# A change to a kernel

A Trainium2 kernel in raw Bass. Each change is traced through the code before it is run; then its result is given, and at the end why.

## The inputs

From the reference program:

~~~python
kernel_name = 'mk_xattn_ffn_d1_seqx_r8_af38a8'
~~~

The reference program's inputs, by name, type and shape:

~~~text
x: float32 [16, 256, 128]
ctx_1024: float32 [16, 1601, 128]
L0_xattn_q_w: float32 [128, 128]
L0_xattn_q_b: float32 [128]
L0_xattn_k_w: float32 [128, 128]
L0_xattn_k_b: float32 [128]
L0_xattn_v_w: float32 [128, 128]
L0_xattn_v_b: float32 [128]
L0_xattn_o_w: float32 [128, 128]
L0_xattn_o_b: float32 [128]
L0_ffn_router_w: float32 [8, 128]
L0_ffn_w1: float32 [8, 128, 512]
L0_ffn_w2: float32 [8, 512, 128]
~~~

## The kernel

This version passes the check below. Parts that the changes do not touch are left out, as marked.

~~~python
from contextlib import ExitStack
import numpy as np
import concourse.bass as bass
from concourse import mybir
F32 = mybir.dt.float32
F32R = mybir.dt.float32r
BF16 = mybir.dt.bfloat16
I32 = mybir.dt.int32
ALU = mybir.AluOpType
ACT = mybir.ActivationFunctionType
AX = mybir.AxisListType.X
P = 128
BATCHES = 16
TOKENS = 256
CONTEXT = 1601
DIM = 128
HEADS = 16
HD = DIM // HEADS
BLOCK = 64
TILES = TOKENS // P
GROUPS = HEADS // 4
UNITS = GROUPS * TILES
EXPERTS = 8
HIDDEN = 512
ALL = BATCHES * TOKENS
CAPACITY = int(1.25 * ALL * 2 / EXPERTS) + 1
QUEUE = 1344
INIT_P = 64
INIT_R = QUEUE // INIT_P
USED = 1284
ROW = DIM + 2
EPS = 1e-5
MASKED = -1e30
FAR = float(1 << 20)
PARTS = 3
PAIRS = 6
FLAG_ROW = PAIRS * HD
MAX_ROWS = FLAG_ROW + 1
CONST_ROWS = P - FLAG_ROW
KEY_TILE = [0, 0, 1, 2]
CHUNKS = [512, 512, USED - 1024]
FC = HIDDEN // P
IDENT, COSQ, SINQ, COSK, SINK = 0, P, P + TOKENS, P + 2 * TOKENS, P + 3 * TOKENS
DESC8 = P + 4 * TOKENS
LIMIT = DESC8 + 16
START = LIMIT + 8
TOK = START + 8
CONSTS = TOK + 2
WQ, WQR, WK, WKR, WV, WO, WR = (n * DIM for n in range(7))
WEIGHTS = WR + EXPERTS
def build(nc, x, ctx_in, weights, col_bias, row_bias, consts, consts16, q_rows, k_rows, w1, w2, out):
    scr = nc.dram_tensor("parts_scratch", [BATCHES, 2, PARTS, P, TOKENS], BF16).ap()
    scr_m = nc.dram_tensor("maxima_scratch", [2, 2, 2, 16 * P], BF16).ap()
    queues = nc.dram_tensor("queues", [EXPERTS * QUEUE, ROW], F32).ap()
    es = ExitStack()
    with es:
        def sb(name, shape, dt=F32):
            return es.enter_context(nc.sbuf_tensor(name, shape, dt))
        def two(name, shape, dt=F32):
            return [sb(f"{name}{n}", shape, dt) for n in range(2)]
        def sem(name):
            return es.enter_context(nc.semaphore(name))
        bank = [es.enter_context(nc.psum_tensor(f"bank{n}", [P, 512], F32)) for n in range(8)]
# ... lines 64 to 79 left out
        rstd1 = sb("rstd1", [P, TILES])
        xcT = two("xcT", [P, 2 * TOKENS])
        straight = sb("straight", [P, 2, TOKENS])
        turned = sb("turned", [P, 2, TOKENS])
        qk = sb("qk", [P, 2, TOKENS])
        rest = sb("rest", [P, 2, TOKENS])
        parts = sb("parts", [P, PARTS, 2, TOKENS], BF16)
        v_sb = two("v_sb", [P, 3, HEADS, 32])
        maxima = two("maxima", [P, HEADS, TILES])
        max_parts = two("max_parts", [P, 2, 8, TILES], BF16)
        maxT = two("maxT", [2 * 8 * TILES, P], BF16)
        probs = two("probs", [P, 512])
        csb = two("csb", [P, GROUPS, TOKENS])
        recip = two("recip", [P, HEADS])
        ctxn = sb("ctxn", [P, TILES, DIM])
        ctxT = sb("ctxT", [P, TOKENS])
        xres = two("xres", [P, TILES, DIM])
        x1 = two("x1", [P, TILES, DIM])
        stats2 = sb("stats2", [P, TILES, 6])
        mv2 = sb("mv2", [P, TILES, 2])
        var2 = sb("var2", [P, TILES])
        rstd2 = sb("rstd2", [P, TILES])
        rows = two("rows", [P, 2, TILES, ROW])
        base = two("base", [P, TILES, DIM])
        xn2T = sb("xn2T", [P, TOKENS])
        top = sb("top", [P, 2, TILES])
# ... lines 106 to 109 left out
        weighed = sb("weighed", [P, TILES, EXPERTS])
        best = sb("best", [P, 2, TILES])
        logits2 = sb("logits2", [P, TILES, EXPERTS])
        chosen = sb("chosen", [P, 2, TILES, EXPERTS])
        both16 = sb("both16", [P, TILES, EXPERTS], BF16)
        place = sb("place", [P, TILES, EXPERTS])
        over = sb("over", [P, TILES, EXPERTS])
        place2 = sb("place2", [P, TILES, EXPERTS])
        picked = sb("picked", [P, 2, TILES, EXPERTS])
        index = two("index", [P, 2 * TILES], I32)
        empty = sb("empty", [INIT_P, INIT_R, ROW])
        xs = two("xs", [P, 11, ROW])
        w1raw = two("w1raw", [P, HIDDEN])
        w2raw = two("w2raw", [P, FC, DIM])
        w1p = two("w1p", [P, 2, HIDDEN], F32R)
        w2p = two("w2p", [P, 2, FC, DIM], F32R)
        xTp = two("xTp", [P, 2, 512], F32R)
        yT = two("yT", [P, 512])
        ys = two("ys", [P, 4, DIM])
        with ExitStack() as packs:
            def pack_buffers(name, shape):
                return [packs.enter_context(nc.sbuf_tensor(f"{name}{n}", shape, BF16)) for n in range(2)]
            q_pack = pack_buffers("q_pack", [P, HEADS, TOKENS])
            k_pack = pack_buffers("k_pack", [P, 2, HEADS, TOKENS])
        hid = two("hid", [P, FC, 512])
        hidp = two("hidp", [P, 2, FC, 512], F32R)
        S = {}
        for name in """consts_in x_in c_in init_made init_out dump_out v_ones counted half_set
            stats1_s mv1_s var1_s rstd1_s xn1_s xt_mm xct_s q_mm k_mm roped_q roped_k qk_s part1 rest_s part2 part3
            scr_w packed0 packed1 a_mm max_s mparts mt_mm mt_s mscr_w m_packed0 m_packed1 v_mm v_s b_mm prob_s pv_mm csb_s
            ct_mm rec_s norm_s ctxt_mm ctxt_s y_mm xr_in xrb_s x1_s stats2_s mv2_s var2_s rstd2_s xn2_s
            rowcopy_s base_s tok_s base_out0 base_out1 xn2t_mm xn2t_s logit_mm top_s exp_gate gate_s both_s prefix_mm ranked
            router router_psum past_dve past_pool past_sp scattered0 scattered1
            xs_in w_in w_hi w_lo xt2_mm xt_hi xt_lo up_mm silu_s h_hi h_lo down_mm yt_s yt_mm ys_s added0 added1 added2""".split():
            S[name] = sem(name)
        block = es.enter_context(nc.Block())
        def after(eng, name, per, batch, n=None):
            n = per if n is None else n
            if isinstance(batch, int):
                if batch >= BATCHES:
                    batch, n = BATCHES - 1, per
                if batch * per + n <= 0:
                    return
            eng.wait_ge(S[name], batch * per + n)
        def after_same(eng, name, per, par, pair, ahead):
            n = pair + (par + ahead) // 2
            if not isinstance(n, int) or n >= 0:
                eng.wait_ge(S[f"{name}{(par + ahead) % 2}"], n * per + per)
        CONST_LOADS = 11 * 16
        def apart(eng, name):
            eng.sem_inc(S[name], 1)
        def on(batch):
            return not isinstance(batch, int) or 0 <= batch < BATCHES
        FIRST, LOOP, END, LAST = -4, 2, 12, 18
        def steps(eng, body):
            for k in range(FIRST, LOOP):
                body(k, k % 2, k // 2)
            with eng.Fori(0, (END - LOOP) // 2) as n:
                body(n * 2 + LOOP, 0, n + LOOP // 2)
                body(n * 2 + (LOOP + 1), 1, n + LOOP // 2)
            for k in range(END, LAST):
                body(k, k % 2, k // 2)
        EX_LOOP, EX_END = 1, 7
        def experts(eng, body):
            body(0, 0)
            with eng.Fori(0, (EX_END - EX_LOOP) // 2) as n:
                body(n * 2 + EX_LOOP, 1)
                body(n * 2 + (EX_LOOP + 1), 0)
            body(7, 1)
        NCH = len(CHUNKS)
        def chunk_done(eng, name, per, e, c, n=None):
            n = per if n is None else n
            v = (e * NCH + c) * per + n
            if isinstance(e, int) and v <= 0:
                return
            eng.wait_ge(S[name], v)
        def added_all(eng, e):
            for c in range(NCH):
                eng.wait_ge(S[f"added{c}"], e * (16 * len(tiles_of(c))))
        def tiles_of(c):
            return [(4 * c + t, t * P, min(P, CHUNKS[c] - t * P)) for t in range(-(-CHUNKS[c] // P))]
        @block.sync
        def _(sp):
            def load_x(j, par):
                if not on(j):
                    return
                after(sp, "xn1_s", 2, j - 2)
                apart(sp, "past_sp")
                after(sp, "stats1_s", 2, j - 1)
                apart(sp, "past_sp")
                sp.dma_start(xin[par][:], x[j, :, :].rearrange("(t p) c -> p t c", p=P)).then_inc(S["x_in"], 16)
            def load_context(j, par):
                if not on(j):
                    return
                after(sp, "xt_mm", 1, j - 1)
                apart(sp, "past_sp")
                sp.dma_start(cin[par][:], ctx_in[j, 0:TOKENS, :].rearrange("(t p) c -> p t c", p=P)).then_inc(S["c_in"], 16)
# ... lines 207 to 211 left out
            sp.dma_start(cbias[:], col_bias).then_inc(S["consts_in"], 16)
            sp.dma_start(rbias[:], row_bias.unsqueeze(0).to_broadcast([P, 2, DIM])).then_inc(S["consts_in"], 16)
            for n in range(2):
                sp.dma_start(q_pack[n][FLAG_ROW:P, :, :],
                             q_rows.unsqueeze(1).to_broadcast([CONST_ROWS, HEADS, TOKENS])).then_inc(S["consts_in"], 16)
                for v in range(2):
                    sp.dma_start(k_pack[n][FLAG_ROW:P, v, :, :],
                                 k_rows[:, v, :].unsqueeze(1).to_broadcast([CONST_ROWS, HEADS, TOKENS])
                                 ).then_inc(S["consts_in"], 16)
            def pack(j, par, half):
# ... lines 222 to 237 left out
                sp.dma_start(q_pack[par][MAX_ROWS:MAX_ROWS + 2, hs, :],
                             q_rows[1:3, :].unsqueeze(1).to_broadcast([2, 8, TOKENS])).then_inc(S[f"packed{half}"], 16)
                for v in range(2):
                    r0 = 0
                    for run in (3, 2, 1):
                        sp.dma_start(k_pack[par][r0:r0 + run * HD, v, hs, :].rearrange("p h t -> p (h t)"),
                                     src[1, 0:run, :, cs].rearrange("n d f -> (n d) f")).then_inc(S[f"packed{half}"], 16)
                        r0 += run * HD
            def pack_maxima(j, par, half):
                if not on(j):
                    return
                after(sp, "mt_s", 2, j, half + 1)
                apart(sp, "past_sp")
                after(sp, f"m_packed{half}", 16, j - 2)
                sp.dma_start(scr_m[par, half].rearrange("s (r q) -> (s r) q", q=P), maxT[half][:]).then_inc(S["mscr_w"], 16)
                after(sp, "mscr_w", 32, j, 16 * half + 16)
                sp.dma_start(q_pack[par][MAX_ROWS:MAX_ROWS + 2, 8 * half:8 * half + 8, :].rearrange("p h t -> p (h t)"),
                             scr_m[par, half]).then_inc(S[f"m_packed{half}"], 16)
            def body(k, par, pair):
                if not (isinstance(k, int) and k == FIRST):
                    load_x(k + 4, par)
                if on(k - 1):
                    after(sp, "x1_s", 1, k - 3)
                    apart(sp, "past_sp")
                    after(sp, "xrb_s", 1, k - 2)
                    sp.dma_start(xres[1 - par][:], x[k - 1, :, :].rearrange("(t p) c -> p t c", p=P)).then_inc(S["xr_in"], 16)
# ... lines 264 to 268 left out
                if on(k - 2):
                    after(sp, "base_s", 1, k - 2)
                    sp.dma_start(out[bass.ds((k - 2) * TOKENS, TOKENS), :].rearrange("(t p) c -> p t c", p=P),
                                 base[par][:]).then_inc(S[f"base_out{par}"], 16)
                if not (isinstance(k, int) and k == FIRST):
                    load_context(k + 4, par)
                pack(k + 2, par, 0)
                pack_maxima(k + 1, 1 - par, 0)
                pack(k + 2, par, 1)
            steps(sp, body)
            def load_expert(e, par):
                if isinstance(e, int) and e >= EXPERTS:
                    return
                chunk_done(sp, "ys_s", 1, e - 2, NCH - 1)
                apart(sp, "past_sp")
                chunk_done(sp, "xt2_mm", 1, e - 1, 0)
                apart(sp, "past_sp")
                if not isinstance(e, int) or e >= 2:
                    for c in range(NCH):
                        sp.wait_ge(S[f"added{c}"], (e - 1) * (16 * len(tiles_of(c))))
                        apart(sp, "past_sp")
                start = e * QUEUE
                sp.dma_start(xs[par][:, 0:10, :],
                             queues[bass.ds(start, 10 * P), :].rearrange("(p t) c -> p t c", t=10)).then_inc(S["xs_in"], 16)
                sp.dma_start(xs[par][0:USED - 10 * P, 10, :],
                             queues[bass.ds(start + 10 * P, USED - 10 * P), :]).then_inc(S["xs_in"], 16)
            def load_weights(e, par):
                if isinstance(e, int) and e >= EXPERTS:
                    return
                if not isinstance(e, int) or e >= 2:
                    sp.wait_ge(S["w_lo"], (e - 1) * 2)
                    apart(sp, "past_sp")
                if not isinstance(e, int) or e >= 1:
                    sp.wait_ge(S["w_hi"], e * 2)
                    apart(sp, "past_sp")
                sp.dma_start(w1raw[par][:], w1[e, :, :]).then_inc(S["w_in"], 16)
                sp.dma_start(w2raw[par][:], w2[e, :, :].rearrange("(c f) h -> f c h", f=P)).then_inc(S["w_in"], 16)
            load_weights(0, 0)
            for n in range(2):
                sp.wait_ge(S[f"scattered{n}"], BATCHES // 2 * 2 * TILES * 16)
            load_expert(0, 0)
            def body2(e, par):
                load_weights(e + 1, 1 - par)
                load_expert(e + 1, 1 - par)
# ... lines 313 to 315 left out
            for n in range(2):
                sp.wait_ge(S[f"base_out{n}"], 16 * BATCHES // 2)
            added_all(sp, EXPERTS)
        @block.tensor
        def _(pe):
            def mm(o, l, r, start=True, stop=True):
                return nc.tensor.matmul(o, l, r, start=start, stop=stop)
            ab, bb, cb = bank[0:2], bank[2:4], bank[4]
            m0, m1, m2 = bank[5:8]
            def m0_read(k, n):
                after(pe, "v_s", 1, k + 1 if n > 0 else k)
                after(pe, "norm_s", 2, k - 1 if n > 1 else k - 2, 1 if n > 1 else 2)
                after(pe, "roped_q", 2, k + 3 if n > 2 else k + 2)
                after(pe, "ranked", 1, k - 3)
            def m1_read(k, n):
                after(pe, "mt_s", 2, k if n > 0 else k, 2 if n > 0 else 1)
                after(pe, "xct_s", 1, k + 3 if n > 1 else k + 2)
                after(pe, "norm_s", 2, k - 1 if n > 2 else k - 2)
                after(pe, "mt_s", 2, k + 1 if n > 3 else k, 1)
                after(pe, "ctxt_s", 1, k - 2)
            def m2_read(k, n):
                after(pe, "xn2t_s", 1, k - 2 if n > 0 else k - 3)
                after(pe, "router_psum", 1, k - 2 if n > 1 else k - 3)
                after(pe, "roped_k", 2, k + 3 if n > 2 else k + 2)
                after(pe, "x1_s", 1, k - 2)
# ... lines 341 to 385 left out
            def values(k, par):
                j = k + 1
                if on(j):
                    m0_read(k, 0)
                    after(pe, "xct_s", 1, j)
                    for a in range(3):
                        last = mm(m0[:, a * P:(a + 1) * P], xcT[1 - par][:, TOKENS + BLOCK * a:TOKENS + BLOCK * a + P],
                                  wts[:, WV:WV + DIM])
                    last.then_inc(S["v_mm"], 1)
            def maxima_across(k, j, half, n):
                if on(j):
                    m1_read(k, n)
                    after(pe, "mparts", 4, j, 2 * half + 2)
                    nc.tensor.transpose(m1[0:32, 0:64].bitcast(BF16),
                                        max_parts[half][:].rearrange("p s h i -> p (s h i)"), ident16
                                        ).then_inc(S["mt_mm"], 1)
            def inputs_across(k, par):
                j = k + 3
                if on(j):
                    m1_read(k, 1)
                    after(pe, "xn1_s", 2, j)
                    after(pe, "c_in", 16, j)
                    for t in range(TILES):
                        nc.tensor.transpose(m1[:, t * P:(t + 1) * P], xn1[1 - par][:, t, :], ident)
                    for t in range(TILES):
                        last = nc.tensor.transpose(m1[:, (2 + t) * P:(3 + t) * P], cin[1 - par][:, t, :], ident)
                    last.then_inc(S["xt_mm"], 1)
            def project(k, par, m, w, wr, cols, name, free, n):
                if on(k + 3):
                    free(k, n)
                    after(pe, "xct_s", 1, k + 3)
                    mm(m[:, 0:TOKENS], wts[:, w:w + DIM], xcT[1 - par][:, cols:cols + TOKENS])
                    mm(m[:, TOKENS:2 * TOKENS], wts[:, wr:wr + DIM], xcT[1 - par][:, cols:cols + TOKENS]
                       ).then_inc(S[name], 1)
            def context_across(k, par, t):
                j = k - 1
                if on(j):
                    (m0_read if t == 0 else m1_read)(k, 1 + t)
                    after(pe, "csb_s", 2, j)
                    for g in range(GROUPS):
                        last = nc.tensor.transpose((m0, m1)[t][:, g * P:(g + 1) * P],
                                                   csb[1 - par][:, g, t * P:(t + 1) * P], ident)
                    last.then_inc(S["ct_mm"], 1)
            def body(k, par, pair):
                for u in range(UNITS):
# ... lines 431 to 478 left out
                    if u == 0:
                        weigh_values(k - 1, 1 - par, UNITS - 1)
                    else:
                        weigh_values(k, par, u - 1)
            pe.wait_ge(S["consts_in"], CONST_LOADS)
            steps(pe, body)
            up, down, xt, yt = bank[0:4], bank[4], bank[5], bank[6]
            def rows_across(e, par, c):
                c0 = e * NCH + c
                if c == 0:
                    if isinstance(e, int) and e >= EXPERTS:
                        return
                    pe.wait_ge(S["xs_in"], e * 32 + 32)
                chunk_done(pe, "xt_hi", 1, e, c - 1)
                chunk_done(pe, "xt_lo", 1, e, c - 1)
                for t, col, n in tiles_of(c):
                    last = nc.tensor.transpose(xt[:, col:col + n], xs[par][0:n, t, 0:DIM], ident[0:n, 0:n])
                last.then_inc(S["xt2_mm"], 1)
            def hidden(e, par, c, sp_):
                n = CHUNKS[c]
                chunk_done(pe, "xt_lo", 1, e, c)
                if c == 0:
                    pe.wait_ge(S["w_lo"], 2 * e + 2)
                for f in range(FC):
                    chunk_done(pe, "silu_s", FC, e, c - 1, f + 1)
                    for i, (a, b) in enumerate(((0, 0), (1, 0), (0, 1))):
                        last = mm(up[f][:, 0:n], w1p[par][:, a, f * P:(f + 1) * P], xTp[sp_][:, b, 0:n], i == 0, i == 2)
                    last.then_inc(S["up_mm"], 1)
            def out_of_hidden(e, par, c, sp_):
                n = CHUNKS[c]
                chunk_done(pe, "h_lo", 2, e, c)
                chunk_done(pe, "yt_s", 1, e, c - 1)
                for f in range(FC):
                    for i, (a, b) in enumerate(((0, 0), (1, 0), (0, 1))):
                        last = mm(down[:, 0:n], w2p[par][:, a, f, :], hidp[sp_][:, b, f, 0:n],
                                  f == 0 and i == 0, f == FC - 1 and i == 2)
                last.then_inc(S["down_mm"], 1)
            def results_across(e, c, sp_):
                chunk_done(pe, "yt_s", 1, e, c)
                chunk_done(pe, "ys_s", 1, e, c - 1)
                for t, col, n in tiles_of(c):
                    last = nc.tensor.transpose(yt[0:n, (col // P) * DIM:(col // P + 1) * DIM], yT[sp_][:, col:col + n], ident)
                last.then_inc(S["yt_mm"], 1)
            def body2(e, par):
                first = isinstance(e, int) and e == 0
                for c in range(NCH):
                    s = (e_par(par) + c) % 2
                    hidden(e, par, c, s)
                    if c >= 2:
                        results_across(e, c - 2, s)
                    elif not first:
                        results_across(e - 1, c + 1, s)
                    if c < NCH - 1:
                        rows_across(e, par, c + 1)
                    else:
                        rows_across(e + 1, 1 - par, 0)
                    if c >= 1:
                        out_of_hidden(e, par, c - 1, 1 - s)
                    elif not first:
                        out_of_hidden(e - 1, 1 - par, NCH - 1, 1 - s)
            def e_par(par):
                return par * NCH
            rows_across(0, 0, 0)
            experts(pe, body2)
            e = EXPERTS - 1
            s = (NCH * EXPERTS - 1) % 2
            results_across(e, NCH - 2, 1 - s)
            out_of_hidden(e, e % 2, NCH - 1, s)
            results_across(e, NCH - 1, s)
        @block.scalar
        def _(act):
            bb, cb = bank[2:4], bank[4]
            m1, m2 = bank[6:8]
            def exponentials(k, par, u):
                if not on(k):
                    return
                after(act, "b_mm", UNITS, k, u + 1)
                after(act, "pv_mm", UNITS, k, u - 1)
                nc.scalar.activation(probs[u % 2][:], bb[u % 2][:], ACT.Exp).then_inc(S["prob_s"], 1)
            def copy_sums(j, par, p):
                if not on(j):
                    return
                after(act, "pv_mm", UNITS, j, 4 * p + 4)
                after(act, "ct_mm", 2, j - 2)
                nc.scalar.copy(csb[par][:, 2 * p:2 * p + 2, :].rearrange("p g t -> p (g t)"), cb[:]).then_inc(S["csb_s"], 1)
            def copy_maxima(j, half):
                if not on(j):
                    return
                after(act, "mt_mm", 2, j, half + 1)
                after(act, "mscr_w", 32, j - 1, 16 * half + 16)
                nc.scalar.copy(maxT[half][:], m1[0:32, 0:64].bitcast(BF16)).then_inc(S["mt_s"], 1)
            def body(k, par, pair):
# ... lines 571 to 574 left out
                if on(k + 3):
                    after(act, "xt_mm", 1, k + 3)
                    after(act, "v_mm", 1, k + 1)
                    nc.scalar.copy(xcT[1 - par][:], m1[:]).then_inc(S["xct_s"], 1)
                if on(k - 2):
# ... lines 580 to 592 left out
                if on(k - 1):
                    after(act, "ctxt_mm", 1, k - 1)
                    after(act, "y_mm", 1, k - 2)
                    nc.scalar.copy(ctxT[:], m1[:, 0:TOKENS]).then_inc(S["ctxt_s"], 1)
                if on(k + 3):
                    after(act, "qk_s", 1, k + 3)
                    after(act, "scr_w", 32, k + 2)
                    nc.scalar.copy(parts[:, 0, :, :], qk[:]).then_inc(S["part1"], 1)
                exponentials(k, par, 7)
                if on(k + 3):
                    after(act, "rest_s", 1, k + 3)
                    nc.scalar.copy(parts[:, 1, :, :], rest[:]).then_inc(S["part2"], 1)
            steps(act, body)
            up, down, xt = bank[0:4], bank[4], bank[5]
            def split_rows(e, c, s):
                if isinstance(e, int) and e >= EXPERTS:
                    return
                chunk_done(act, "xt2_mm", 1, e, c)
                chunk_done(act, "up_mm", FC, e, c - 2)
                nc.scalar.copy(xTp[s][:, 0, 0:CHUNKS[c]], xt[:, 0:CHUNKS[c]]).then_inc(S["xt_hi"], 1)
            def split_weights(e, par):
                if isinstance(e, int) and e >= EXPERTS:
                    return
                act.wait_ge(S["w_in"], 32 * e + 32)
                chunk_done(act, "down_mm", 1, e - 2, NCH - 1)
                nc.scalar.copy(w1p[par][:, 0, :], w1raw[par][:]).then_inc(S["w_hi"], 1)
                nc.scalar.copy(w2p[par][:, 0, :, :], w2raw[par][:]).then_inc(S["w_hi"], 1)
            def copy_results(e, c, s):
                chunk_done(act, "down_mm", 1, e, c)
                chunk_done(act, "yt_mm", 1, e, c - 2)
                nc.scalar.copy(yT[s][:, 0:CHUNKS[c]], down[:, 0:CHUNKS[c]]).then_inc(S["yt_s"], 1)
            split_weights(0, 0)
            split_rows(0, 0, 0)
            def body2(e, par):
                first = isinstance(e, int) and e == 0
                for c in range(NCH):
                    s = (par * NCH + c) % 2
                    for f in range(FC):
                        chunk_done(act, "up_mm", FC, e, c, f + 1)
                        chunk_done(act, "h_lo", 2, e, c - 2, f // 2 + 1)
                        nc.scalar.activation(hid[s][:, f, 0:CHUNKS[c]], up[f][:, 0:CHUNKS[c]], ACT.Silu
                                             ).then_inc(S["silu_s"], 1)
                    if c < NCH - 1:
                        split_rows(e, c + 1, 1 - s)
                    else:
                        split_rows(e + 1, 0, 1 - s)
                    if c >= 1:
                        copy_results(e, c - 1, 1 - s)
                    elif not first:
                        copy_results(e - 1, NCH - 1, 1 - s)
                    if c == 0:
                        split_weights(e + 1, 1 - par)
            experts(act, body2)
            copy_results(EXPERTS - 1, NCH - 1, (NCH * EXPERTS - 1) % 2)
        @block.vector
        def _(dve):
            v = nc.vector
            ab, m0, m1, m2 = bank[0:2], bank[5], bank[6], bank[7]
            desc8 = cst[:, DESC8:DESC8 + 16].rearrange("p (t e) -> p t e", t=TILES)
            def spread(ap, n):
                return ap.unsqueeze(2).to_broadcast([P, TILES, n])
            def maximum(j, par, u):
                if not on(j):
                    return
                hg, i2 = divmod(u, TILES)
                after(dve, "a_mm", UNITS, j, u + 1)
                v.reduce_max(maxima[par][:, 4 * hg:4 * hg + 4, i2],
                             ab[u % 2][:].rearrange("p (h c) -> p h c", c=P), AX).then_inc(S["max_s"], 1)
            def maximum_parts(j, par, half):
                if not on(j):
                    return
                after(dve, "max_s", UNITS, j, 4 * half + 4)
                after(dve, "mt_mm", 2, j - 1, half + 1)
                src = maxima[par][:, 8 * half:8 * half + 8, :]
                v.tensor_scalar(max_parts[half][:, 0, :, :], src, -1.0, None, ALU.mult).then_inc(S["mparts"], 1)
                after(dve, "mparts", 4, j, 2 * half + 1)
                v.scalar_tensor_tensor(max_parts[half][:, 1, :, :], src, -1.0, max_parts[half][:, 0, :, :],
                                       ALU.mult, ALU.subtract).then_inc(S["mparts"], 1)
            def normalise_stats(j, src, stats, mv, var, a, b, c):
                for t in range(TILES):
                    v.bn_stats(stats[:, t, :], src[:, t, :]).then_inc(S[a], 1)
                after(dve, a, 2, j)
                apart(dve, "past_dve")
                for t in range(TILES):
                    v.bn_aggr(mv[:, t, :], stats[:, t, :]).then_inc(S[b], 1)
                after(dve, b, 2, j)
                v.tensor_scalar(var[:], mv[:, :, 1], EPS, None, ALU.add).then_inc(S[c], 1)
            def normalise_write(dst, src, mv, rstd, name):
                for t in range(TILES):
                    v.tensor_scalar(dst(t), src[:, t, :], mv[:, t, 0:1], rstd[:, t:t + 1], ALU.subtract, ALU.mult
                                    ).then_inc(S[name], 1)
            def context(k, t, m):
                if not on(k - 1):
                    return
                after(dve, "ct_mm", 2, k - 1, t + 1)
                after(dve, "norm_s", 2, k - 2, t + 1)
                sums = m[:].rearrange("p (h c) -> p h c", c=32)
                v.reciprocal(recip[t][:], sums[:, :, HD]).then_inc(S["rec_s"], 1)
                after(dve, "rec_s", 2, k - 1, t + 1)
                after(dve, "ctxt_mm", 1, k - 2)
                v.tensor_tensor(ctxn[:, t, :].rearrange("p (h c) -> p h c", c=HD), sums[:, :, 0:HD],
                                recip[t][:].unsqueeze(2).to_broadcast([P, HEADS, HD]), ALU.mult).then_inc(S["norm_s"], 1)
            def rope(k, name, mms, m, which, c0, b0):
                if not on(k + 3):
                    return
                after(dve, mms, 1, k + 3)
                for i, dst in enumerate((straight, turned)):
                    v.scalar_tensor_tensor(dst[:, which, :], m[:, i * TOKENS:(i + 1) * TOKENS], cbias[:, b0 + i:b0 + i + 1],
                                           cst[:, c0 + i * TOKENS:c0 + (i + 1) * TOKENS], ALU.add, ALU.mult
                                           ).then_inc(S[name], 1)
            ROUTER = 17
            def choose(k):
# ... lines 705 to 708 left out
                def link(ins):
                    n[0] += 1
                    ins.then_inc(S["router"], 1)
                    after(dve, "router", ROUTER, j, n[0])
# ... lines 713 to 722 left out
                link(v.reduce_max(top[:, 1, :], logits2[:], AX))
                v.tensor_tensor(diff[:], top[:, 1, :], top[:, 0, :], ALU.subtract).then_inc(S["top_s"], 1)
                link(v.tensor_tensor(eq[:], logits2[:], spread(top[:, 1, :], EXPERTS), ALU.is_equal))
                link(v.tensor_tensor(weighed[:], eq[:], desc8, ALU.mult))
# ... lines 727 to 730 left out
            def rank(k, par):
# ... lines 732 to 735 left out
                def link(ins):
                    n[0] += 1
                    ins.then_inc(S["router"], 1)
                    after(dve, "router", ROUTER, j, n[0])
# ... lines 740 to 756 left out
                v.tensor_copy(rows[par][:, 0, :, DIM], gate[:, 1, :]).then_inc(S["gate_s"], 1)
                v.tensor_tensor(rows[par][:, 1, :, DIM], gate[:, 1, :], ediff[:], ALU.mult).then_inc(S["gate_s"], 1)
            v.memset(v_sb[0][:], 0.0).then_inc(S["v_ones"], 1)
            v.memset(v_sb[1][:], 0.0).then_inc(S["v_ones"], 1)
# ... lines 761 to 818 left out
            xt, yt = bank[5], bank[6]
            def rest_of_rows(e, c, s):
                if isinstance(e, int) and e >= EXPERTS:
                    return
                chunk_done(dve, "xt_hi", 1, e, c)
                v.tensor_tensor(xTp[s][:, 1, 0:CHUNKS[c]], xt[:, 0:CHUNKS[c]], xTp[s][:, 0, 0:CHUNKS[c]].bitcast(F32),
                                ALU.subtract).then_inc(S["xt_lo"], 1)
            def rest_of_weights(e, par):
                if isinstance(e, int) and e >= EXPERTS:
                    return
                dve.wait_ge(S["w_hi"], 2 * e + 2)
                v.tensor_tensor(w1p[par][:, 1, :], w1raw[par][:], w1p[par][:, 0, :].bitcast(F32), ALU.subtract
                                ).then_inc(S["w_lo"], 1)
                v.tensor_tensor(w2p[par][:, 1, :, :], w2raw[par][:], w2p[par][:, 0, :, :].bitcast(F32), ALU.subtract
                                ).then_inc(S["w_lo"], 1)
            def weigh_results(e, par, c, s):
                chunk_done(dve, "yt_mm", 1, e, c)
                back, since = (c - 2) % NCH, e if c >= 2 else e - 1
                if not isinstance(e, int) or since >= 0:
                    each = 16 * len(tiles_of(back))
                    dve.wait_ge(S[f"added{back}"], since * each + each)
                full = [t for t in tiles_of(c) if t[2] == P]
                part = [t for t in tiles_of(c) if t[2] < P]
                t0, m = full[0][0], len(full)
                ins = v.tensor_tensor(ys[s][:, 0:m, :], yt[:, 0:m * DIM].rearrange("p (t c) -> p t c", c=DIM),
                                      xs[par][:, t0:t0 + m, DIM:DIM + 1].to_broadcast([P, m, DIM]), ALU.mult)
                for t, col, n in part:
                    i = col // P
                    ins = v.tensor_tensor(ys[s][0:n, i, :], yt[0:n, i * DIM:(i + 1) * DIM],
                                          xs[par][0:n, t, DIM:DIM + 1].to_broadcast([n, DIM]), ALU.mult)
                ins.then_inc(S["ys_s"], 1)
            rest_of_weights(0, 0)
            rest_of_rows(0, 0, 0)
            def body2(e, par):
                first = isinstance(e, int) and e == 0
                for c in range(NCH):
                    s = (par * NCH + c) % 2
                    if c >= 2:
                        weigh_results(e, par, c - 2, s)
                    elif not first:
                        weigh_results(e - 1, 1 - par, c + 1, s)
                    for g in range(2):
                        chunk_done(dve, "silu_s", FC, e, c, 2 * g + 2)
                        chunk_done(dve, "down_mm", 1, e, c - 2)
                        src = hid[s][:, 2 * g:2 * g + 2, 0:CHUNKS[c]]
                        v.tensor_copy(hidp[s][:, 0, 2 * g:2 * g + 2, 0:CHUNKS[c]], src).then_inc(S["h_hi"], 1)
                        chunk_done(dve, "h_hi", 2, e, c, g + 1)
                        v.tensor_tensor(hidp[s][:, 1, 2 * g:2 * g + 2, 0:CHUNKS[c]], src,
                                        hidp[s][:, 0, 2 * g:2 * g + 2, 0:CHUNKS[c]].bitcast(F32), ALU.subtract
                                        ).then_inc(S["h_lo"], 1)
                    if c < NCH - 1:
                        rest_of_rows(e, c + 1, 1 - s)
                    else:
                        rest_of_rows(e + 1, 0, 1 - s)
                    if c == 0:
                        rest_of_weights(e + 1, 1 - par)
            experts(dve, body2)
            e = EXPERTS - 1
            s = (NCH * EXPERTS - 1) % 2
            weigh_results(e, e % 2, NCH - 2, 1 - s)
            weigh_results(e, e % 2, NCH - 1, s)
        @block.gpsimd
        def _(pool):
            g = nc.gpsimd
            g.memset(empty[:], 0.0).then_inc(S["init_made"], 1)
            g.memset(half_neg[:], -0.5).then_inc(S["half_set"], 1)
            pool.wait_ge(S["init_made"], 1)
            pool.dma_start(out[ALL:ALL + QUEUE, :].rearrange("(p r) c -> p r c", p=INIT_P),
                           empty[:, :, 0:DIM]).then_inc(S["dump_out"], 16)
            g.iota(empty[:, :, DIM + 1].bitcast(I32), pattern=[[1, INIT_R]], base=ALL, channel_multiplier=INIT_R
                   ).then_inc(S["init_made"], 1)
            pool.wait_ge(S["init_made"], 2)
# ... lines 891 to 897 left out
            def body(k, par, pair):
                if isinstance(k, int) and k == 1:
                    pool.wait_ge(S["init_out"], 16 * EXPERTS)
                if on(k - 2):
                    j = k - 2
                    after(pool, "xn2_s", 2, j)
                    apart(pool, "past_pool")
                    g.tensor_copy(rows[par][:, 1, :, 0:DIM], rows[par][:, 0, :, 0:DIM]).then_inc(S["rowcopy_s"], 1)
                    g.tensor_tensor(base[par][:], x1[par][:], rows[par][:, 0, :, 0:DIM], ALU.add).then_inc(S["base_s"], 1)
                    after(pool, "tok_s", 2, j - 1)
                    apart(pool, "past_pool")
                    g.tensor_copy(rows[par][:, :, :, DIM + 1].bitcast(I32),
                                  tok[:].unsqueeze(1).to_broadcast([P, 2, TILES])).then_inc(S["tok_s"], 1)
                    after(pool, "tok_s", 2, j, 1)
                    apart(pool, "past_pool")
                    g.tensor_scalar(tok[:], tok[:], float(TOKENS), None, ALU.add).then_inc(S["tok_s"], 1)
                if on(k - 1):
                    after(pool, "xr_in", 16, k - 1)
                    g.tensor_tensor(xres[1 - par][:], xres[1 - par][:],
                                    rbias[:, 1, :].unsqueeze(1).to_broadcast([P, TILES, DIM]), ALU.add
                                    ).then_inc(S["xrb_s"], 1)
                if on(k + 4):
# ... lines 920 to 922 left out
                if on(k + 3):
                    after(pool, "part1", 1, k + 3)
                    after(pool, "part2", 1, k + 2)
                    g.tensor_tensor(rest[:], qk[:], parts[:, 0, :, :], ALU.subtract).then_inc(S["rest_s"], 1)
                if on(k - 1):
                    after(pool, "var2_s", 1, k - 1)
                    after(pool, "xn2_s", 2, k - 2)
                    g.tensor_tensor(rstd2[:], var2[:], half_neg[:], ALU.pow).then_inc(S["rstd2_s"], 1)
                if on(k + 3):
                    after(pool, "part2", 1, k + 3)
                    g.tensor_tensor(parts[:, 2, :, :], rest[:], parts[:, 1, :, :], ALU.subtract).then_inc(S["part3"], 1)
                if on(k - 2):
                    j = k - 2
                    after(pool, "gate_s", 3, j)
                    after(pool, "rowcopy_s", 1, j)
                    after(pool, "tok_s", 2, j)
                    apart(pool, "past_pool")
                    for n in range(2 * TILES):
                        g.indirect_dma_start(queues, bass.IndirectOffsetOnAxis(ap=index[par][:, n:n + 1], axis=0),
                                             rows[par][:, n // TILES, n % TILES, :], None,
                                             bounds_check=EXPERTS * QUEUE - 1, oob_is_err=False).then_inc(S[f"scattered{par}"], 16)
            steps(pool, body)
            for n in range(2):
                pool.wait_ge(S[f"base_out{n}"], 16 * BATCHES // 2)
            pool.wait_ge(S["dump_out"], 16)
            def body2(e, par):
                for c in range(NCH):
                    s = (par * NCH + c) % 2
                    chunk_done(pool, "ys_s", 1, e, c)
                    if c == 0 and (not isinstance(e, int) or e > 0):
                        added_all(pool, e)
                    apart(pool, "past_pool")
                    for t, col, n in tiles_of(c):
                        g.indirect_dma_start(out, bass.IndirectOffsetOnAxis(
                            ap=xs[par][0:n, t, DIM + 1:DIM + 2].bitcast(I32), axis=0),
                            ys[s][0:n, col // P, :], None, compute_op=ALU.add).then_inc(S[f"added{c}"], 16)
            experts(pool, body2)
            added_all(pool, EXPERTS)
def shape_constants():
    f = np.float32
    c = np.zeros((P, CONSTS), f)
    c[:, IDENT:IDENT + P] = np.eye(P, dtype=f)
    half = HD // 2
    freqs = (f(1.0) / f(10000.0) ** (np.arange(half, dtype=f) / f(half))).astype(f)
    ang = np.arange(TOKENS, dtype=f)[None, :] * freqs[(np.arange(P) // HEADS) % half][:, None]
    cos, sin = np.cos(ang).astype(f), np.sin(ang).astype(f)
    sin = np.where((np.arange(P) // HEADS < half)[:, None], -sin, sin)
# ... lines 970 to 973 left out
    c[:, DESC8:DESC8 + 16] = np.tile(EXPERTS - e, 2)
# ... lines 975 to 994 left out
def kernel(x, ctx_1024, L0_xattn_q_w, L0_xattn_q_b, L0_xattn_k_w, L0_xattn_k_b, L0_xattn_v_w, L0_xattn_v_b,
# ... lines 996 to 998 left out
    def by_dim(w, turn):
        a = np.asarray(w).reshape((HEADS, HD) + np.asarray(w).shape[1:])
        if turn:
            a = np.concatenate([a[:, HD // 2:], a[:, :HD // 2]], axis=1)
        a = np.swapaxes(a, 0, 1)
        return a.reshape((DIM,) + a.shape[2:])
# ... lines 1005 to 1016 left out
    ins = [nc.dram_tensor(n, a.shape, mybir.dt.from_np(a.dtype), kind="ExternalInput").ap() for n, a in arrays.items()]
    out = nc.dram_tensor("out", [ALL + QUEUE, DIM], F32, kind="ExternalOutput").ap()
# ... lines 1019 to 1022 left out
~~~

## The check

Each version is built for the chip and then run in the instruction-level simulator with its race detector on. The run must end, and the outputs must be finite and agree with the reference within bounds. A version can fail by a data race, a semaphore race, a deadlock, NaN or inf, wrong values, a read of memory that it has not written, or a refusal by the build. The simulator fills memory that was never written with NaN and refuses most reads of bytes that still belong to an earlier tile. The race detector takes semaphore waits and drains, with what follows from them, as order. Queue order serves between TensorE's matmuls and transposes, except in the row-tile case below; on another engine it does not order a compute instruction's write after an earlier compute instruction's read, whatever the distance. It also counts as data races, when nothing orders them, two engines on one PSUM bank and 32-partition quadrant, reads included; two matmuls from different row tiles of one tiling mode into one bank and quadrant; and two Pool instructions in which different Q7 cores both read or both write the same 16 partitions, the cores being counted from each operand's start partition. A wait on an engine's compute instruction covers its earlier compute instructions. Most reads of SBUF or PSUM bytes last written under another tensor's name are refused, padding included.

## Change 1, to the kernel above

~~~diff
--- before.py
+++ after.py
@@ -119,6 +119,8 @@
         index = two("index", [P, 2 * TILES], I32)
         empty = sb("empty", [INIT_P, INIT_R, ROW])
         xs = two("xs", [P, 11, ROW])
+        row_gate = two("row_gate", [P, 11])
+        row_token = two("row_token", [P, 11], I32)
         w1raw = two("w1raw", [P, HIDDEN])
         w2raw = two("w2raw", [P, FC, DIM])
         w1p = two("w1p", [P, 2, HIDDEN], F32R)
@@ -140,7 +142,7 @@
             ct_mm rec_s norm_s ctxt_mm ctxt_s y_mm xr_in xrb_s x1_s stats2_s mv2_s var2_s rstd2_s xn2_s
             rowcopy_s base_s tok_s base_out0 base_out1 xn2t_mm xn2t_s logit_mm top_s exp_gate gate_s both_s prefix_mm ranked
             router router_psum past_dve past_pool past_sp scattered0 scattered1
-            xs_in w_in w_hi w_lo xt2_mm xt_hi xt_lo up_mm silu_s h_hi h_lo down_mm yt_s yt_mm ys_s added0 added1 added2""".split():
+            xs_in tags_s w_in w_hi w_lo xt2_mm xt_hi xt_lo up_mm silu_s h_hi h_lo down_mm yt_s yt_mm ys_s added0 added1 added2""".split():
             S[name] = sem(name)
         block = es.enter_context(nc.Block())
         def after(eng, name, per, batch, n=None):
@@ -279,14 +281,11 @@
             def load_expert(e, par):
                 if isinstance(e, int) and e >= EXPERTS:
                     return
-                chunk_done(sp, "ys_s", 1, e - 2, NCH - 1)
-                apart(sp, "past_sp")
+                if not isinstance(e, int) or e >= 2:
+                    sp.wait_ge(S["tags_s"], (e - 1) * 4)
+                    apart(sp, "past_sp")
                 chunk_done(sp, "xt2_mm", 1, e - 1, 0)
                 apart(sp, "past_sp")
-                if not isinstance(e, int) or e >= 2:
-                    for c in range(NCH):
-                        sp.wait_ge(S[f"added{c}"], (e - 1) * (16 * len(tiles_of(c))))
-                        apart(sp, "past_sp")
                 start = e * QUEUE
                 sp.dma_start(xs[par][:, 0:10, :],
                              queues[bass.ds(start, 10 * P), :].rearrange("(p t) c -> p t c", t=10)).then_inc(S["xs_in"], 16)
@@ -500,15 +499,15 @@
                 if c == 0:
                     pe.wait_ge(S["w_lo"], 2 * e + 2)
                 for f in range(FC):
-                    chunk_done(pe, "silu_s", FC, e, c - 1, f + 1)
+                    chunk_done(pe, "h_hi", FC, e, c - 1, f + 1)
                     for i, (a, b) in enumerate(((0, 0), (1, 0), (0, 1))):
                         last = mm(up[f][:, 0:n], w1p[par][:, a, f * P:(f + 1) * P], xTp[sp_][:, b, 0:n], i == 0, i == 2)
                     last.then_inc(S["up_mm"], 1)
             def out_of_hidden(e, par, c, sp_):
                 n = CHUNKS[c]
-                chunk_done(pe, "h_lo", 2, e, c)
                 chunk_done(pe, "yt_s", 1, e, c - 1)
                 for f in range(FC):
+                    chunk_done(pe, "h_lo", FC, e, c, f + 1)
                     for i, (a, b) in enumerate(((0, 0), (1, 0), (0, 1))):
                         last = mm(down[:, 0:n], w2p[par][:, a, f, :], hidp[sp_][:, b, f, 0:n],
                                   f == 0 and i == 0, f == FC - 1 and i == 2)
@@ -524,10 +523,6 @@
                 for c in range(NCH):
                     s = (e_par(par) + c) % 2
                     hidden(e, par, c, s)
-                    if c >= 2:
-                        results_across(e, c - 2, s)
-                    elif not first:
-                        results_across(e - 1, c + 1, s)
                     if c < NCH - 1:
                         rows_across(e, par, c + 1)
                     else:
@@ -536,6 +531,10 @@
                         out_of_hidden(e, par, c - 1, 1 - s)
                     elif not first:
                         out_of_hidden(e - 1, 1 - par, NCH - 1, 1 - s)
+                    if c >= 2:
+                        results_across(e, c - 2, s)
+                    elif not first:
+                        results_across(e - 1, c + 1, s)
             def e_par(par):
                 return par * NCH
             rows_across(0, 0, 0)
@@ -628,14 +627,19 @@
                 for c in range(NCH):
                     s = (par * NCH + c) % 2
                     for f in range(FC):
+                        if f == FC - 1:
+                            if c < NCH - 1:
+                                split_rows(e, c + 1, 1 - s)
+                            else:
+                                split_rows(e + 1, 0, 1 - s)
                         chunk_done(act, "up_mm", FC, e, c, f + 1)
-                        chunk_done(act, "h_lo", 2, e, c - 2, f // 2 + 1)
+                        chunk_done(act, "h_lo", FC, e, c - 2, f + 1)
                         nc.scalar.activation(hid[s][:, f, 0:CHUNKS[c]], up[f][:, 0:CHUNKS[c]], ACT.Silu
                                              ).then_inc(S["silu_s"], 1)
-                    if c < NCH - 1:
-                        split_rows(e, c + 1, 1 - s)
-                    else:
-                        split_rows(e + 1, 0, 1 - s)
+                        if f == 0:
+                            chunk_done(act, "down_mm", 1, e, c - 2)
+                        nc.scalar.activation(hidp[s][:, 0, f, 0:CHUNKS[c]], up[f][:, 0:CHUNKS[c]], ACT.Silu
+                                             ).then_inc(S["h_hi"], 1)
                     if c >= 1:
                         copy_results(e, c - 1, 1 - s)
                     elif not first:
@@ -833,6 +837,8 @@
                                 ).then_inc(S["w_lo"], 1)
             def weigh_results(e, par, c, s):
                 chunk_done(dve, "yt_mm", 1, e, c)
+                if isinstance(e, int) or c == 0:
+                    dve.wait_ge(S["tags_s"], 4 * e + 4)
                 back, since = (c - 2) % NCH, e if c >= 2 else e - 1
                 if not isinstance(e, int) or since >= 0:
                     each = 16 * len(tiles_of(back))
@@ -841,11 +847,11 @@
                 part = [t for t in tiles_of(c) if t[2] < P]
                 t0, m = full[0][0], len(full)
                 ins = v.tensor_tensor(ys[s][:, 0:m, :], yt[:, 0:m * DIM].rearrange("p (t c) -> p t c", c=DIM),
-                                      xs[par][:, t0:t0 + m, DIM:DIM + 1].to_broadcast([P, m, DIM]), ALU.mult)
+                                      row_gate[par][:, t0:t0 + m].unsqueeze(2).to_broadcast([P, m, DIM]), ALU.mult)
                 for t, col, n in part:
                     i = col // P
                     ins = v.tensor_tensor(ys[s][0:n, i, :], yt[0:n, i * DIM:(i + 1) * DIM],
-                                          xs[par][0:n, t, DIM:DIM + 1].to_broadcast([n, DIM]), ALU.mult)
+                                          row_gate[par][0:n, t:t + 1].to_broadcast([n, DIM]), ALU.mult)
                 ins.then_inc(S["ys_s"], 1)
             rest_of_weights(0, 0)
             rest_of_rows(0, 0, 0)
@@ -853,23 +859,21 @@
                 first = isinstance(e, int) and e == 0
                 for c in range(NCH):
                     s = (par * NCH + c) % 2
+                    for f in range(FC):
+                        if f == FC - 1:
+                            if c < NCH - 1:
+                                rest_of_rows(e, c + 1, 1 - s)
+                            else:
+                                rest_of_rows(e + 1, 0, 1 - s)
+                        chunk_done(dve, "silu_s", FC, e, c, f + 1)
+                        chunk_done(dve, "h_hi", FC, e, c, f + 1)
+                        v.tensor_tensor(hidp[s][:, 1, f, 0:CHUNKS[c]], hid[s][:, f, 0:CHUNKS[c]],
+                                        hidp[s][:, 0, f, 0:CHUNKS[c]].bitcast(F32), ALU.subtract
+                                        ).then_inc(S["h_lo"], 1)
                     if c >= 2:
                         weigh_results(e, par, c - 2, s)
                     elif not first:
                         weigh_results(e - 1, 1 - par, c + 1, s)
-                    for g in range(2):
-                        chunk_done(dve, "silu_s", FC, e, c, 2 * g + 2)
-                        chunk_done(dve, "down_mm", 1, e, c - 2)
-                        src = hid[s][:, 2 * g:2 * g + 2, 0:CHUNKS[c]]
-                        v.tensor_copy(hidp[s][:, 0, 2 * g:2 * g + 2, 0:CHUNKS[c]], src).then_inc(S["h_hi"], 1)
-                        chunk_done(dve, "h_hi", 2, e, c, g + 1)
-                        v.tensor_tensor(hidp[s][:, 1, 2 * g:2 * g + 2, 0:CHUNKS[c]], src,
-                                        hidp[s][:, 0, 2 * g:2 * g + 2, 0:CHUNKS[c]].bitcast(F32), ALU.subtract
-                                        ).then_inc(S["h_lo"], 1)
-                    if c < NCH - 1:
-                        rest_of_rows(e, c + 1, 1 - s)
-                    else:
-                        rest_of_rows(e + 1, 0, 1 - s)
                     if c == 0:
                         rest_of_weights(e + 1, 1 - par)
             experts(dve, body2)
@@ -946,15 +950,25 @@
                 pool.wait_ge(S[f"base_out{n}"], 16 * BATCHES // 2)
             pool.wait_ge(S["dump_out"], 16)
             def body2(e, par):
+                pool.wait_ge(S["xs_in"], e * 32 + 32)
+                if not isinstance(e, int) or e > 0:
+                    added_all(pool, e - 1)
+                apart(pool, "past_pool")
+                for n, a, b in ((P, 0, 10), (USED - 10 * P, 10, 11)):
+                    g.tensor_copy(row_gate[par][0:n, a:b], xs[par][0:n, a:b, DIM]).then_inc(S["tags_s"], 1)
+                    g.tensor_copy(row_token[par][0:n, a:b], xs[par][0:n, a:b, DIM + 1].bitcast(I32)
+                                  ).then_inc(S["tags_s"], 1)
                 for c in range(NCH):
                     s = (par * NCH + c) % 2
                     chunk_done(pool, "ys_s", 1, e, c)
+                    if c == 0:
+                        pool.wait_ge(S["tags_s"], 4 * e + 4)
                     if c == 0 and (not isinstance(e, int) or e > 0):
                         added_all(pool, e)
                     apart(pool, "past_pool")
                     for t, col, n in tiles_of(c):
                         g.indirect_dma_start(out, bass.IndirectOffsetOnAxis(
-                            ap=xs[par][0:n, t, DIM + 1:DIM + 2].bitcast(I32), axis=0),
+                            ap=row_token[par][0:n, t:t + 1], axis=0),
                             ys[s][0:n, col // P, :], None, compute_op=ALU.add).then_inc(S[f"added{c}"], 16)
             experts(pool, body2)
             added_all(pool, EXPERTS)
~~~

### Trace

1. Hunks in order.
- New `row_gate` (F32) and `row_token` (I32), two each, `[P, 11]`; new semaphore `tags_s`.
- `load_expert`: the `ys_s` and `added{c}` waits go, `tags_s >= (e-1)*4` comes.
- PE `hidden` waits `h_hi` (FC per chunk) instead of `silu_s`; `out_of_hidden` waits `h_lo` per f; `results_across` moves after `out_of_hidden`.
- ACT: `split_rows` moves before f=3; a second Silu writes `hidp[s][:, 0, f]` and increments `h_hi`; new `down_mm` wait at f=0.
- DVE: gates come from `row_gate` after a `tags_s` wait; `tensor_copy` is dropped; subtraction runs per f; `rest_of_rows` moves before f=3; `weigh_results` moves last.
- Pool: four copies xs -> row_gate/row_token per expert, `tags_s` +4; scatter indices come from `row_token`.

2. Counts. `h_hi` was DVE's, 2 per chunk; now ACT adds 4 per chunk. `h_lo` is 4 per chunk by DVE. Printed waiters all use FC: PE `hidden`, PE `out_of_hidden`, ACT `h_lo`, DVE `h_hi`. At e=0, c=0, f=3, PE's `h_hi` value is -4+4 = 0, so it returns. ACT's `h_lo` for c=1 is -4+f+1 <= 0 and returns; c=2 f=0 waits 1. At e=1, c=0, f=0: (3-1)*4+1 = 9, chunk (0,2) f=0. Consistent.

3. `up[f]` banks 0 to 3. ACT reads each twice; `h_hi` is on the second read, and PE rewrites `up[f]` only after `h_hi` of chunk c-1, f+1. DVE does not touch these banks. Closed by `chunk_done(pe, "h_hi", FC, e, c - 1, f + 1)`.

4. `hid[s]` and `hidp[s]`. Can ACT overwrite `hidp[s][:,0,f]` while PE still reads chunk c-2? At f=0, ACT waits `down_mm` for c-2, incremented on that group's last matmul, so it covers every f. DVE's reads of `hid` and `hidp` part 0 at c-2 are covered by `h_lo` for c-2, f+1, waited before the first Silu. DVE writes part 1 after `h_hi` of c, which follows ACT's `down_mm` wait; the order carries over. DVE reads both ACT outputs after `silu_s` and `h_hi`. No gap here.

5. These buffers reuse the pack space: packs take 2*8192 + 2*16384 = 49152 bytes, `hid` 2*8192 and `hidp` 2*16384, the same. The first writer of `hidp` is now ACT. Its first write follows `up_mm >= 1`, a PE instruction after all phase-one matmuls, whose earlier PE work is covered. `hid` was already written under this wait. The waits for the pack DMAs lie in PE lines left out; the dependence is the old one reached through `silu_s`.

6. `xTp` and bank 5. `split_rows(e, c+1, 1-s)` waits `xt2_mm` of c+1 and all four `up_mm` of c-1, so the buffer's last readers are done. DVE waits `xt_hi`, then writes part 1. PE's next transpose into `xt` waits both `xt_hi` and `xt_lo`. ACT and DVE reads of bank 5 are ordered by `xt_hi`.

7. Does moving `split_rows` before f=3 make a cycle? ACT then needs `xt2_mm(c+1)`, issued by PE after the whole of `hidden(c)`. `hidden(c)` f=3 needs `h_hi(c-1)` f=3, from ACT's previous body. `rows_across(c+1)` needs `xt_hi(c)`, `xt_lo(c)`, also earlier. No cycle.

8. The rest of chunk c. PE: `out_of_hidden(c-1)` needs `yt_s(c-2)` and `h_lo(c-1)`, both from bodies c-1. `results_across(c-2)` needs `yt_s(c-2)` (ACT body c-1) and `ys_s(c-3)` (DVE body c-1, fed by `yt_mm(c-3)` from PE body c-1). ACT `copy_results(c-1)` needs `down_mm(c-1)` from PE body c before `results_across`, and `yt_mm(c-3)`. DVE `weigh_results(c-2)` comes after its h_lo work and waits `yt_mm(c-2)`. No wait points forward.

9. Expert boundary. PE body (e,2) needs `xs_in` for e+1; SP needs `tags_s >= 4e`, that is expert e-1's copies. Pool makes those at the start of body2(e-1), after `ys_s(e-2,2)`, which DVE gives in body (e-1,1). For e+1 = 1 there is no tags wait. DVE's `tags_s >= 4e+4` in body (e,2) needs Pool past `ys_s(e-1,2)`, from body (e,1). Closes. The last expert: `tags_s` reaches 32 = 4*7+4, and `load_expert(8)` returns.

10. `xs[par]` overwrite without the removed waits. Readers are now PE transposes and Pool copies. For load e: `tags_s >= (e-1)*4` covers copies through e-2, and `xt2_mm >= (e-1)*3+1` covers transposes of e-2. DVE and the scatter DMAs no longer read `xs`, so the dropped `ys_s` and `added` waits have nothing left to guard.

11. `row_gate[par]` at e against DVE reads of e-2: Pool passed `ys_s(e-1, 2)` in the body before. `row_token[par]` against scatter DMAs of e-2: `added_all(pool, e - 1)` waits (e-1)*64 on added0, added1 and (e-1)*48 on added2, covering experts 0 to e-2. Can e-1's in-flight increments meet that wait early? Body2(e-1) at c=0 had waited the same values before issuing its DMAs, so the count already stood there. At e=1 the value is 0; the old `weigh_results(e-1, 1)` also produces 0 at the first loop trip.

12. `xs_in`: is load e complete when load e+1 starts? Load e+1 waits `xt2_mm(e,0)`, itself behind `xs_in >= 32e+32`. Pool's wait on that value therefore means load e's data; by the Trainium skill's DMA page, a later load in flight on the same semaphore could otherwise fill the count.

13. First writes. Copies fill `[0:128, 0:10]` and `[0:4, 10:11]`. Chunk 2 is 260 rows: tiles 8, 9 full, tile 10 with n=4. Every read fits. DVE in the register loop waits tags only at c=0; c=1, 2 of that expert come later on DVE. Expert 0's wait is in the integer body. Pool waits `tags_s >= 4e+4` itself before the DMAs read indices.

14. Legality. Pool copies are SBUF to SBUF, all starting at partition 0, so cores match; tokens are at most 4096+1343, exact even through fp32. A Silu from PSUM to an F32R SBUF tile is an ACT write like the existing `nc.scalar.copy` into `xTp`. Part 0 is Silu rounded, part 1 is `hid` minus it: the same values as before. The four new tensors are 44 bytes per partition each.

15. Weighing: no cycle, stale buffer or unordered bank use follows from the printed lines. The riskiest new access is ACT's write of `hidp[s][:, 0, f]`, closed by the f=0 `down_mm` wait and the `h_lo` wait; next is Pool's overwrite of `row_token`, closed by `added_all(pool, e - 1)`. The version is expected to pass.

Verdict before the run: it passes the check (chance of passing: 88 in 100).

### Result

The version passed the check.

## Why change 1 passed

A near version read memory that it had not written, or went out of bounds:

~~~text
RuntimeError: Attempt to read data for sbuf tensor xs0 (id: 77) accessed memory that's partially uninitialized
~~~

From that version to this one:

~~~diff
--- before.py
+++ after.py
@@ -283,5 +283,5 @@
                     return
                 if not isinstance(e, int) or e >= 2:
-                    sp.wait_ge(S["tags_s"], (e - 1) * 2)
+                    sp.wait_ge(S["tags_s"], (e - 1) * 4)
                     apart(sp, "past_sp")
                 chunk_done(sp, "xt2_mm", 1, e - 1, 0)
@@ -839,5 +839,5 @@
                 chunk_done(dve, "yt_mm", 1, e, c)
                 if isinstance(e, int) or c == 0:
-                    dve.wait_ge(S["tags_s"], 2 * e + 2)
+                    dve.wait_ge(S["tags_s"], 4 * e + 4)
                 back, since = (c - 2) % NCH, e if c >= 2 else e - 1
                 if not isinstance(e, int) or since >= 0:
@@ -952,15 +952,16 @@
             def body2(e, par):
                 pool.wait_ge(S["xs_in"], e * 32 + 32)
-                chunk_done(pool, "ys_s", 1, e - 1, NCH - 1)
                 if not isinstance(e, int) or e > 0:
                     added_all(pool, e - 1)
                 apart(pool, "past_pool")
-                g.tensor_copy(row_gate[par][:], xs[par][:, :, DIM]).then_inc(S["tags_s"], 1)
-                g.tensor_copy(row_token[par][:], xs[par][:, :, DIM + 1].bitcast(I32)).then_inc(S["tags_s"], 1)
+                for n, a, b in ((P, 0, 10), (USED - 10 * P, 10, 11)):
+                    g.tensor_copy(row_gate[par][0:n, a:b], xs[par][0:n, a:b, DIM]).then_inc(S["tags_s"], 1)
+                    g.tensor_copy(row_token[par][0:n, a:b], xs[par][0:n, a:b, DIM + 1].bitcast(I32)
+                                  ).then_inc(S["tags_s"], 1)
                 for c in range(NCH):
                     s = (par * NCH + c) % 2
                     chunk_done(pool, "ys_s", 1, e, c)
                     if c == 0:
-                        pool.wait_ge(S["tags_s"], 2 * e + 2)
+                        pool.wait_ge(S["tags_s"], 4 * e + 4)
                     if c == 0 and (not isinstance(e, int) or e > 0):
                         added_all(pool, e)
~~~

The place most easily broken is the Pool copies' source extent. `xs` is `[P, 11, ROW]`, but `load_expert` fills only `xs[par][:, 0:10, :]` and `xs[par][0:USED - 10 * P, 10, :]`. Since USED - 10 * P = 1284 - 1280 = 4, slot 10 is written on partitions 0 to 3 only.

The near version copied `xs[par][:, :, DIM]` and `xs[par][:, :, DIM + 1]` whole, so it also read slot 10 on the other 124 partitions. The message names `xs0`, "partially uninitialized". It does not name the instruction; the first `row_gate` copy is the likely one.

The line that prevents this is `for n, a, b in ((P, 0, 10), (USED - 10 * P, 10, 11)):`, which gives the copies exactly the two loaded rectangles. Later readers fit too: chunk 2 has 260 rows, so tiles 8 and 9 are full and tile 10 uses `0:n` with n = 4. Two rectangles times two copies make four increments per expert, which `4 * e + 4` in Pool matches.

The near version's removed `chunk_done(pool, "ys_s", 1, e - 1, NCH - 1)` was redundant: Pool already waits for `ys_s` of every chunk in the previous expert's body.

The deciding rule, that unwritten bytes may as a rule not be read, comes from the check and the message; the extents come from the code.

On a chip. No chip run of this version is shown, and a pass in the simulator leaves that open.

The trace in hindsight. The forecast was right. Step 13 decided it: it gives the copies as `[0:128, 0:10]` and `[0:4, 10:11]` and fits the later reads to them. It does not set the copies' source beside the two loads of `xs`, the comparison the near version fails; the ranges it lists do equal those loads.

Recounted: 49152 bytes on both sides, `h_hi` wait 9, `added2` step 48, final `tags_s` 32.

Step 8 leaves out the DVE wait on `added{c}` before `ys` is rewritten; it points back to chunk c-2 and closes. Step 5 leaned on left-out PE lines for the pack DMAs; the pass raised no race there. The simulator pass also settles the `split_rows` order and the `xs` reuse for the checker only.

To carry over. When a change copies a partly loaded tile into a side buffer, compare the copy's source range with the ranges the DMAs wrote, above all in the last partial slot, and recount the semaphore if the copy is split.
